# A change to a kernel

A Trainium2 kernel in raw Bass. Each change is traced through the code before it is run; then its result is given, and at the end why.

## The inputs

The reference program's inputs, by name, type and shape:

~~~text
L0_attn_x: float32 [4, 1024, 128]
L0_attn_w_qkv: float32 [128, 384]
L0_attn_b_qkv: float32 [384]
L0_attn_w_out: float32 [128, 128]
L0_attn_b_out: float32 [128]
L0_ffn_gate_w: float32 [16, 128]
L0_ffn_gate_bias: float32 [16]
L0_ffn_Wg: float32 [16, 64, 128]
L0_ffn_Wu: float32 [16, 64, 128]
L0_ffn_Wd: float32 [16, 128, 64]
L0_ffn_Ws_g: float32 [128, 128]
L0_ffn_Ws_u: float32 [128, 128]
L0_ffn_Ws_d: float32 [128, 128]
~~~

## The kernel

This version passes the check below. Parts that the changes do not touch are left out, as marked.

~~~python
import itertools
from contextlib import ExitStack
import concourse.bass as bass
from concourse import mybir
F32 = mybir.dt.float32
F32R = mybir.dt.float32r
F16 = mybir.dt.float16
BF16 = mybir.dt.bfloat16
ALU = mybir.AluOpType
ACT = mybir.ActivationFunctionType
AX_X = mybir.AxisListType.X
P = 128
B, S, D = 4, 1024, 128
H, HD = 16, 8
HG = H // 4
HEADS = (1, 2, 3, 0)
GLOBAL = HG - 1
WINDOW = 32
BLK = 32
NBLK = S // BLK
CH = 512
NCH = S // CH
TPC = CH // P
NT = S // P
BPC = CH // BLK
LOC = CH // (2 * BLK)
E, TOPK, NGRP, TOPG = 16, 4, 4, 2
I = 64
EP = E // 2
NUP = EP + 1
ROUTE_SCALE = 2.5
LN_EPS = 1e-5
Q_SCALE = float(HD) ** -0.5
QTR = 256
ATT, EXP = (0, 1, 2), (3, 4, 5)
ACC, Y = 6, 7
BANKS = 8
LAG_PV = 4
LAG_DOWN = 3
NPROB = 6
NHID = 5
NWT = 3
SPLIT_PAIR = 6
MAX_BEFORE = 1
MAX_BEHIND = 2
CTX0 = 26
CTX1 = 38
ROUTE_PARTS = 7
C32 = {"ident": 128, "vmask": HG * BLK, "eye32": BLK, "onerow": 1, "lower": NGRP * NGRP, "win": 2 * BLK, "win0": 2 * BLK}
C16 = {"q_a": HG * P, "q_b": HG * P, "k_a": HG * P, "k_b": HG * P, "negmax": P, "eye": P}
CBF = {"identb": 128, "win": CH, "win0": CH}
def fields(sizes):
    at, out = 0, {}
    for name, n in sizes.items():
        out[name] = (at, at + n)
        at += n
    return out, at
def global_tiles():
    return [(j, c, max(BLK * j, CH * c), CH * (c + 1) - max(BLK * j, CH * c))
            for c in range(NCH) for j in range(BPC * (c + 1))]
def global_max_tiles():
    return [(j, c, min(CH, BLK * (j + 1) - CH * c)) for j in range(NBLK) for c in range(j // BPC + 1)]
GT, GM = global_tiles(), global_max_tiles()
CUT = BPC
SCORES = [NBLK // LOC] * (HG - 1) + [len(GT)]
SCORES_BEFORE = [sum(SCORES[:g]) for g in range(HG + 1)]
MAXES = [NBLK // LOC] * (HG - 1) + [len(GM)]
COST = {"up": 1920, "down": 860, "q": 640, "k": 2688, "v": 350, "vn": 860, "qsel": 516, "ksel": 516,
        "qfull": 600, "score": 500, "max": 510, "pv": 180, "proj": 2580, "outT": 365, "xT": 430, "gate": 2580,
        "cwT": 602, "route": 1120, "stats": 2500, "ln": 1500, "pads": 1560, "kpads": 1105, "ctx": 1300,
        "norm": 2000, "weights": 1200}
COLUMN = {"score": 0.54, "max": 0.9, "pv": 2.7}
PAUSES = {"pads": 10, "maxdone": 2500, "global0": 2500, "global1": 2500, "xT": 450, "q": 1547, "qk": 2600,
          "route": 450, "cwT": 1116, "out": 2, "z": 1750, "experts": 3, "second": 3, "routing": 3, "values": 3,
          "rest": 1275, "ctx": 5, "early": 2486}
def pause(name):
    return ("pause", PAUSES[name])
def cost(s):
    kind = s[0]
    if kind == "pause":
        return s[1]
    if kind in COLUMN and s[1] == GLOBAL:
        return 60 + (GM if kind == "max" else GT)[s[2]][-1] * COLUMN[kind]
    return COST.get(kind, 0)
def merged(a, b):
    at_a, at_b = sum(map(cost, a)) or 1, sum(map(cost, b)) or 1
    out, i, done_a, done_b = [], 0, 0, 0
    for step in a:
        while i < len(b) and (done_b + cost(b[i]) / 2) / at_b <= done_a / at_a:
            done_b += cost(b[i])
            out.append(b[i])
            i += 1
        out.append(step)
        done_a += cost(step)
    return out + b[i:]
WEIGHT_TILES = [("weights", kind, lo, min(lo + 4, NUP)) for kind in range(3) for lo in range(0, NUP, 4)]
def prepare_steps():
    return ([("xT", 0), ("xT", 1), pause("xT"), ("gate",)]
            + merged([pause("q"), ("q", 0), ("k", 0), ("q", 1), ("k", 1), pause("qk")] + heads_ready(0) + [pause("route")],
                     [pause("routing")] + [("route", i) for i in range(ROUTE_PARTS)]))
def value_steps():
    return [step for c in range(NCH) for step in [("vn", c)] + [("v", c, i) for i in range(4)]]
def heads_ready(g):
    maxes = [("max", g, n) for n in range(MAXES[g])]
    half = CUT if g == GLOBAL else MAXES[g] // 2
    return ([("qsel", g, c) for c in range(NCH)] + [("ksel", g, c) for c in range(NCH)] + [("pads", g), pause("pads")]
            + maxes[:half] + [("maxdone", g, 0), ("kpads", g)] + maxes[half:] + [("maxdone", g, 1)])
def operands(g):
    return [("qfull", g, c) for c in range(NCH)]
def run_steps(g, first=0, last=None):
    out, last = [], SCORES[g] if last is None else last
    for n in range(first, last + LAG_PV):
        if n < last:
            out.append(("score", g, n))
        if n >= first + LAG_PV:
            out.append(("pv", g, n - LAG_PV))
    return out
def expert_steps(c):
    out = []
    for t in range(NUP + LAG_DOWN):
        if 1 <= t <= NUP:
            out.append(("times", c, t - 1))
        if t < NUP:
            out.append(("up", c, t))
        if t >= LAG_DOWN:
            out.append(("down", c, t - LAG_DOWN))
    return out
def gate_steps(c):
    return [("z", c), pause("z"), ("z2", c)]
FIRST_EXPERTS = expert_steps(0) + gate_steps(0)
SPLIT = FIRST_EXPERTS.index(("up", 0, SPLIT_PAIR))
def output_steps():
    return [("ctx", 1, 0), pause("ctx"), ("ctx", 1, 1), ("proj", 0), ("mul", 0), ("proj", 1), ("mul", 1), ("outT", 0), ("outT", 1)]
def batch_steps(more):
# ... lines 135 to 141 left out
    local += merged(run_steps(GLOBAL - 1), ready[:cut] + [pause("global0")]) + [("norm", GLOBAL - 1, 0)]
    local += ready[cut:cut + MAX_BEFORE] + [("qfull", GLOBAL, 0)] + ready[cut + MAX_BEFORE:cut + MAX_BEFORE + MAX_BEHIND]
    local += merged(run_steps(GLOBAL, 0, CUT), ready[cut + MAX_BEFORE + MAX_BEHIND:] + [pause("global1"), ("qfull", GLOBAL, 1)])
    rest = run_steps(GLOBAL, CUT) + [("norm", GLOBAL, 1)]
    rest[CTX0:CTX0] = [("ctx", 0, 0)]
    rest[CTX1:CTX1] = [("ctx", 0, 1)]
    rest = [("norm", GLOBAL, 0), pause("rest")] + rest
    before = merged(local, FIRST_EXPERTS[SPLIT:] + [pause("second")] + expert_steps(1) + gate_steps(1))
# ... lines 150 to 178 left out
    def add(self, tile, bank, signalled):
        self.place[tile] = (bank, self.fills[bank], self.empties[bank])
        self.fills[bank] += signalled
        self.empties[bank] += 1
FIRST = Section([("stats",), ("fill", 0), ("ln", 0), ("ln", 1), ("setup",), ("small",)]
                + merged(prepare_steps(), [("fill", 1)] + WEIGHT_TILES) + [("vbias",), ("ones",)]
                + [("cwT", c) for c in range(NCH)] + merged(value_steps(), FIRST_EXPERTS[:SPLIT]))
BODY = Section(batch_steps(True))
LAST = Section(batch_steps(False))
class At:
    def __init__(self, section, b):
        self.section, self.b, self.steps = section, b, section.steps
        self.next = 0 if section is FIRST else b + 1
    def of(self, step):
        return self.next if step in FIRST_EXPERTS[:SPLIT] else self.b
    def bank(self, tile):
        return self.section.place[tile][0]
    def filled(self, tile):
        bank, fills, _ = self.section.place[tile]
        if self.section is FIRST:
            return fills + 1
        return self.b * BODY.fills[bank] + (FIRST.fills[bank] + fills + 1)
    def free(self, tile):
        bank, _, empties = self.section.place[tile]
        if self.section is FIRST:
            return empties + 1
        return self.b * BODY.empties[bank] + (FIRST.empties[bank] + empties + 1)
    def taken(self, tile):
        return self.free(tile) + 1
def build(nc, x, w_qkv, b_qkv, w_out, b_out, gate_w, gate_bias, Wg, Wu, Wd, Ws_g, Ws_u, Ws_d,
          c32, c16, out):
    with ExitStack() as ctx:
        def sb(name, shape, dt=F32):
            return ctx.enter_context(nc.sbuf_tensor(name, shape, dt))
        def sem(name):
            return ctx.enter_context(nc.semaphore(name))
        banks = [ctx.enter_context(nc.psum_tensor(f"bank{i}", [P, CH], F32)) for i in range(BANKS)]
# ... lines 216 to 219 left out
        def const32(name):
            return k32[:, f32at[name][0]:f32at[name][1]]
        def const16(name, g=0):
            return k16[:, f16at[name][0] + g * P:f16at[name][0] + (g + 1) * P]
        def constbf(name):
            return kbf[:, bfat[name][0]:bfat[name][1]]
        ident = const32("ident")
        vmask = const32("vmask").rearrange("p (g c) -> p g c", g=HG)
        stage = sb("stage", [P, 3, NUP, P])
        up_hi = sb("up_hi", [P, 2, NUP, P], F32R)
        up_lo = sb("up_lo", [P, 2, NUP, P], F32R)
        down_w = sb("down_w", [P, NUP, P])
# ... lines 232 to 242 left out
        gb = sb("gb", [P, E])
        pairsel = sb("pairsel", [96, EP, P], F32R)
        repeat = sb("repeat", [P, 4, P], F32R)
        vn_hi = sb("vn_hi", [P, CH], F32R)
        vn_lo = sb("vn_lo", [P, CH], F32R)
        half = sb("half", [P, NT])
        xin = sb("xin", [P, NT, D])
        xres = sb("xres", [P, NT, D])
# ... lines 251 to 258 left out
        xl = sb("xl", [P, S], F32R)
        qkh = sb("qkh", [P, 2, S], F16)
        qkl = sb("qkl", [P, 2, S], F16)
        vbd = sb("vbd", [P, NBLK, HG, 2 * BLK])
        qtmp = sb("qtmp", [P, S], F16)
        qpad = sb("qpad", [P, NBLK, 4, BLK], F16)
        qall = sb("qall", [P, 2, S], F16)
        kall = sb("kall", [P, 2, S], F16)
        kpad = sb("kpad", [P, 2, NBLK, 4, BLK], F16)
        mxp = sb("mxp", [P, 2, NBLK])
        maxd = sb("maxd", [P, NBLK, BLK], F16)
        prob = stage[:].rearrange("p k t m -> p (k t m)")[:, 0:NPROB * CH].rearrange("p (n q) -> p n q", n=NPROB)
        ctxT = sb("ctxT", [P, S])
        denT = sb("denT", [P, S])
        sT = sb("sT", [P, S])
# ... lines 274 to 297 left out
        filled = [sem(f"bank{i}_filled") for i in range(BANKS)]
        emptied = [sem(f"bank{i}_emptied") for i in range(BANKS)]
        k32_loaded = sem("k32_loaded")
        wqkv_loaded = sem("wqkv_loaded")
        k16_loaded = sem("k16_loaded")
        consts_ready = sem("consts_ready")
        hi_ready = sem("hi_ready")
        vn_hi_ready = sem("vn_hi_ready")
        cw_hi_ready = sem("cw_hi_ready")
        small_loaded = sem("small_loaded")
        weights_loaded = [sem(f"{name}_loaded") for name in ("gates", "ups", "downs")]
        fills_ready = sem("fills_ready")
# ... lines 310 to 321 left out
        kpad_ready = sem("kpad_ready")
        max_ready = sem("max_ready")
        maxd_ready = sem("maxd_ready")
        pv_done = sem("pv_done")
# ... lines 326 to 335 left out
        def chunk(c):
            return slice(CH * c, CH * (c + 1))
        def sections(eng, walk):
            walk(At(FIRST, 0))
            with eng.Fori(0, B - 1) as b:
                walk(At(BODY, b))
            walk(At(LAST, B - 1))
        def all_taken(eng, at, tiles, own=None):
            last = {at.bank(tile): tile for tile in tiles}
            for bank, tile in last.items():
                if bank != own:
                    eng.wait_ge(emptied[bank], at.taken(tile))
# ... lines 348 to 359 left out
            def of_batch(v, b):
                return v[b] if isinstance(b, int) else v[bass.ds(b, 1)].rearrange("a p t d -> p (a t) d")
            def batch(at):
                b = at.b
                if at.section is BODY:
                    sp.wait_ge(xl_ready, NCH * b + NCH)
                    sp.dma_start(xin[:], of_batch(x_v, b + 1)).then_inc(x_loaded, 16)
                for c in range(NCH):
                    sp.wait_ge(stored[c], 16 * b + 16)
                sp.dma_start(xres[:], of_batch(x_v, b)).then_inc(xres_loaded, 16)
                for c in range(NCH):
                    sp.wait_ge(emptied[at.bank(("outT", c))], at.taken(("outT", c)))
                    sp.dma_start(of_batch(out_v, b)[:, TPC * c:TPC * (c + 1), :], xres[:, TPC * c:TPC * (c + 1), :])\
                        .then_inc(stored[c], 16)
# ... lines 374 to 379 left out
        def _(pe):
            def fill(at, tile):
                pe.wait_ge(emptied[at.bank(tile)], at.free(tile))
                return banks[at.bank(tile)]
            def done(at, tile, ins):
                ins.then_inc(filled[at.bank(tile)], 1)
            def parts3(ps, w_hi, w_lo, x_hi, x_lo):
                pe.matmul(ps[:], w_hi, x_hi, start=True, stop=False)
                pe.matmul(ps[:], w_lo, x_hi, start=False, stop=False)
                return pe.matmul(ps[:], w_hi, x_lo, start=False, stop=True)
            def quarters(t, spans):
                out = []
                for j, q0, col, cols in spans:
                    q = q0
                    while q < q0 + cols:
                        to = min(q0 + cols, (q // QTR + 1) * QTR)
                        out.append((t, j, q // QTR, q, col + q - q0, to - q))
                        q = to
                return out
            def walk(at):
                b, opened = at.b, set()
                for s in at.steps:
# ... lines 402 to 444 left out
                    elif kind == "v":
                        c, i = s[1], s[2]
                        if i == 0:
                            pe.wait_ge(emptied[at.bank(("vn", c))], at.taken(("vn", c)))
                        ps = fill(at, s)
                        pe.matmul(ps[:], repeat[:, i, :], vn_hi[:], start=True, stop=False)
                        done(at, s, pe.matmul(ps[:], repeat[:, i, :], vn_lo[:], start=False, stop=True))
                    elif kind == "gate":
                        tiles = [("xT", i) for i in range(NCH)] + ([("small",)] if at.section is FIRST else [])
                        all_taken(pe, at, tiles, at.bank(s))
# ... lines 455 to 514 left out
                    elif kind == "score":
                        g, n = s[1], s[2]
                        if n == 0 and g != GLOBAL:
                            all_taken(pe, at, [("qfull", g, i) for i in range(NCH)], at.bank(s))
                        elif g == GLOBAL and n in (0, CUT):
                            all_taken(pe, at, [("qfull", g, int(n == CUT))], at.bank(s))
                        if n == 0:
                            pe.wait_ge(kpad_ready, b * HG + (g + 1))
                        ps = fill(at, s)
                        if g == GLOBAL:
                            j, c, q0, cols = GT[n]
                            diag = q0 == BLK * j
                            ins = pe.matmul(ps[:, 0:cols], kpad[:, g % 2, j, :, :], qall[:, g % 2, q0:q0 + cols],
                                            start=True, stop=not diag, skip_group_check=True)
                            if diag:
                                ins = pe.matmul(ps[:, 0:BLK], constbf("identb"), constbf("win")[:, 0:BLK],
                                                start=False, stop=True, skip_group_check=True)
                        else:
                            pe.matmul(ps[:], constbf("identb"), constbf("win"), start=True, stop=False,
                                      skip_group_check=True)
# ... lines 535 to 541 left out
                    elif kind == "pv":
                        g, n = s[1], s[2]
                        half = int(g == GLOBAL and n >= CUT)
                        sums = ("acc", g, half)
                        if n == CUT * half:
                            fill(at, sums)
                            opened = set()
                        acc = banks[at.bank(sums)]
                        if g == GLOBAL:
                            j, c, q0, cols = GT[n]
                            pieces = quarters(SCORES_BEFORE[g] + n, [(j, q0, 0, cols)])
                        elif n % 2 == 0:
                            continue
                        else:
# ... lines 556 to 559 left out
                        tile = ("score", g, n)
                        pe.wait_ge(emptied[at.bank(tile)], at.taken(tile))
                        for t, j, qt, q, col, cols in pieces:
                            r, o = 64 * (qt % 2), QTR * (qt // 2 - half) + q % QTR
                            ins = pe.matmul(acc[r:r + 64, o:o + cols], vbd[:, j, HEADS[g], :], prob[:, t % NPROB, col:col + cols],
                                            start=r not in opened, stop=False, skip_group_check=True)
                            opened.add(r)
                        ins.then_inc(pv_done, 1 if g == GLOBAL else 2)
                    elif kind == "proj":
                        c = s[1]
                        pe.wait_ge(ctx_ready, b * 2 * NCH + (2 * c + 2))
# ... lines 571 to 608 left out
        def _(act):
# ... lines 610 to 615 left out
            def walk(at):
                b = at.b
                for s in at.steps:
                    kind = s[0]
                    if kind == "setup":
# ... lines 621 to 624 left out
                            act.activation(tile[:, 1:LOC], const32("win").unsqueeze(1).broadcast_to([P, LOC - 1, 2 * BLK]), ACT.Copy)
# ... lines 626 to 628 left out
                        act.activation(pairsel[:].rearrange("p t (e i) -> p (t e) i", e=2),
                                       const32("eye32")[0:96, 0:E].unsqueeze(2).broadcast_to([96, E, I]), ACT.Copy, scale=0.5)\
                            .then_inc(consts_ready, 1)
                        continue
                    if kind == "ones":
                        act.wait_ge(k32_loaded, 16)
                        act.activation(vbd[:, :, :, BLK:2 * BLK].rearrange("p j g c -> p j (g) c"),
                                       vmask.unsqueeze(1).broadcast_to([P, NBLK, HG, BLK]), ACT.Copy).then_inc(consts_ready, 1)
                        continue
                    if kind == "weights":
                        k, lo, hi = s[1], s[2], s[3]
# ... lines 640 to 669 left out
                    if kind == "norm":
                        g, c = s[1], s[2]
                        done = SCORES_BEFORE[g] + CUT if g == GLOBAL and c == 0 else SCORES_BEFORE[g + 1]
                        act.wait_ge(pv_done, b * SCORES_BEFORE[HG] + done)
                        acc, heads = banks[at.bank(("acc", g, c))], slice(32 * HEADS[g], 32 * HEADS[g] + 32)
                        for u in range(2):
                            for part, to in enumerate((ctxT, denT)):
                                r = 64 * u + 32 * part
                                if g == GLOBAL:
                                    q = CH * c + QTR * u
                                    ins = act.activation(to[heads, q:q + QTR], acc[r:r + 32, 0:QTR], ACT.Copy)
                                else:
                                    ins = act.activation(to[heads, :].rearrange("p (v u q) -> p u v q", u=2, q=QTR)[:, u],
                                                         acc[r:r + 32, :].rearrange("p (v q) -> p v q", q=QTR), ACT.Copy)
                        ins.then_inc(emptied[at.bank(("acc", g, c))], 1)
                        continue
                    if kind in ("vn", "cwT"):
                        act.wait_ge(filled[at.bank(s)], at.filled(s))
                        if kind == "vn":
                            act.activation(vn_hi[:], banks[at.bank(s)][:], ACT.Copy).then_inc(vn_hi_ready, 1)
                        else:
                            act.activation(cwT[0:E, chunk(s[1])], banks[at.bank(s)][0:E, :], ACT.Copy).then_inc(cw_hi_ready, 1)
                        continue
                    if kind not in ("xT", "q", "k", "gate", "qsel", "ksel", "qfull", "score", "proj"):
# ... lines 694 to 715 left out
                    elif kind == "qfull":
                        act.activation(qall[:, s[1] % 2, chunk(s[2])], ps[:], ACT.Copy).then_inc(freed, 1)
                    elif kind == "score":
                        g, n = s[1], s[2]
                        t = SCORES_BEFORE[g] + n
                        cols = GT[n][3] if g == GLOBAL else CH
                        if t >= NPROB:
                            act.wait_ge(pv_done, b * SCORES_BEFORE[HG] + (t - NPROB + 1))
                        act.activation(prob[:, t % NPROB, 0:cols], ps[:, 0:cols], ACT.Exp).then_inc(freed, 1)
                    elif kind == "proj":
                        act.activation(sT[:, chunk(s[1])], ps[:], ACT.Identity, bias=bs[:], scale=0.5).then_inc(freed, 1)
            sections(act, walk)
        @block.vector
        def _(dve):
            def credits():
                for r in emptied:
                    dve.sem_inc(r, 1)
                for st in stored:
                    dve.sem_inc(st, 16)
                dve.memset(ones_row[:], 1.0).then_inc(small_ready, 1)
                dve.memset(qpad[:], 0.0)
            def setup():
                dve.wait_ge(wqkv_loaded, 16)
                dve.tensor_copy(wqk_hi[:], wqkv[:, 0:2 * D])
                dve.drain()
                dve.tensor_tensor(wqk_lo[:], wqkv[:, 0:2 * D], wqk_hi[:].bitcast(F32), ALU.subtract)\
                    .then_inc(small_ready, 1)
            def tt(out_, a, b_, op):
                return dve.tensor_tensor(out_, a, b_, op)
            def ts(out_, a, s1, s2, op0, op1=None):
                return dve.tensor_scalar(out_, a, s1, s2, op0, op1) if op1 else dve.tensor_scalar(out_, a, s1, s2, op0)
            def routing(part):
                def over(a, shape, axis):
                    return a.unsqueeze(axis).broadcast_to(shape)
                NG = [P, NT, NGRP, NGRP]
# ... lines 751 to 829 left out
            def walk(at):
# ... lines 831 to 833 left out
                for s in at.steps:
# ... lines 835 to 869 left out
                    elif kind in ("maxdone", "kpads"):
                        g = s[1]
                        if kind == "maxdone":
                            if g != GLOBAL or s[2] == 0:
                                continue
                            dve.drain()
                            tt(mxp[:, 0, BPC:NBLK], mxp[:, 0, BPC:NBLK], mxp[:, 1, BPC:NBLK], ALU.max).then_inc(max_ready, 1)
                            continue
                        all_taken(dve, at, [("ksel", g, i) for i in range(NCH)])
                        for h in range(4):
                            r = slice(32 * h, 32 * h + 32)
                            ins = dve.tensor_copy(kpad[r, g % 2, :, h, :], kall[r, g % 2, :].rearrange("p (j q) -> p j q", q=BLK))
                        ins.then_inc(kpad_ready, 1)
                    elif kind == "fill":
                        dve.memset(kpad[:, s[1]], 0.0)
# ... lines 885 to 889 left out
                    elif kind == "route":
                        if s[1] == 0:
                            dve.wait_ge(emptied[at.bank(("gate",))], at.taken(("gate",)))
                        routing(s[1])
                    elif kind == "ctx":
                        c, q = s[1], CH * s[1] + QTR * s[2]
                        sums = ("acc", GLOBAL, c)
                        dve.wait_ge(emptied[at.bank(sums)], at.taken(sums))
                        dve.reciprocal(denT[:, q:q + QTR], denT[:, q:q + QTR]).then_inc(rec_ready, 1)
                    elif kind == "z":
                        c = s[1]
# ... lines 901 to 925 left out
                    elif kind in ("weights", "small", "vbias", "vn", "v", "cwT", "max", "outT"):
# ... lines 927 to 937 left out
                        elif kind == "vbias":
                            ts(bs[:], ps[:, 0:1], bo, 0.5, ALU.add, ALU.mult).then_inc(freed, 1)
                        elif kind == "vn":
                            dve.wait_ge(vn_hi_ready, at.next * NCH + s[1] + 1)
                            tt(vn_lo[:], ps[:], vn_hi[:].bitcast(F32), ALU.subtract).then_inc(freed, 1)
                        elif kind == "v":
                            c, i = s[1], s[2]
                            tt(vbd[:].rearrange("p (t i) g c -> p i t g c", i=4)[:, i, TPC * c:TPC * (c + 1), :, 0:BLK],
                               ps[:].rearrange("p (j g c) -> p j g c", j=4, g=HG),
                               vmask.unsqueeze(1).broadcast_to([P, 4, HG, BLK]), ALU.mult).then_inc(freed, 1)
                        elif kind == "cwT":
                            c = s[1]
                            dve.wait_ge(cw_hi_ready, at.next * NCH + c + 1)
                            tt(cwT[32:32 + E, chunk(c)], ps[0:E, :], cwT[0:E, chunk(c)].bitcast(F32), ALU.subtract).then_inc(freed, 1)
                        elif kind == "max":
                            g, n = s[1], s[2]
# ... lines 954 to 967 left out
        def _(pool):
            def walk(at):
                b = at.b
                if at.section is FIRST:
                    pool.memset(half[:], -0.5)
                    pool.memset(pre[:], 0.0)
                    pool.memset(k96, 0.0).then_inc(fills_ready, 1)
                    pool.drain()
                for s in at.steps:
                    kind = s[0]
                    if kind == "stats":
                        pool.wait_ge(var_ready, at.next + 1)
                        pool.tensor_tensor(y0[:], ve[:], half[:], ALU.pow).then_inc(pow_ready, 1)
                    elif kind == "xT":
                        c = s[1]
# ... lines 983 to 990 left out
                    elif kind == "maxdone":
                        g, c = s[1], s[2]
                        if g == GLOBAL and c == 1:
                            pool.wait_ge(max_ready, b + 1)
                        else:
                            tile = ("max", g, CUT - 1 if g == GLOBAL else MAXES[g] // 2 * (c + 1) - 1)
                            pool.wait_ge(emptied[at.bank(tile)], at.taken(tile))
                        blocks = slice(BPC * c, BPC * (c + 1))
                        pool.tensor_tensor(maxd[:, blocks, :], mxp[:, 0, blocks].unsqueeze(2).broadcast_to([P, BPC, BLK]),
# ... lines 1000 to 1020 left out
_INS = ["L0_attn_x", "L0_attn_w_qkv", "L0_attn_b_qkv", "L0_attn_w_out", "L0_attn_b_out", "L0_ffn_gate_w",
        "L0_ffn_gate_bias", "L0_ffn_Wg", "L0_ffn_Wu", "L0_ffn_Wd", "L0_ffn_Ws_g", "L0_ffn_Ws_u", "L0_ffn_Ws_d"]
_OUTS = [((B, S, D), "float32")]
def constants():
    import numpy as np
    rows, cols = np.arange(P)[:, None], np.arange(P)[None, :]
    head, r = rows // BLK, rows % BLK
    f32 = {
        "ident": rows == cols,
        "vmask": np.tile(head == np.arange(BLK)[None, :] // HD, (1, HG)),
# ... lines 1031 to 1033 left out
    f32 |= {
        "lower": np.tile((np.arange(NGRP)[None, :] < np.arange(NGRP)[:, None]).reshape(1, -1), (P, 1)),
    }
    feature_head, dim = rows // HD, rows % HD
    def select(g, groups):
        out = np.zeros((P, P), bool)
        for part in groups:
            out |= cols == (feature_head - 4 * g) * BLK + part * HD + dim
        return out & (feature_head // 4 == g)
# ... lines 1043 to 1049 left out
    def packed(parts, sizes, dtype):
        return np.concatenate([np.asarray(parts[n]).astype(dtype) for n in sizes], 1)
    return {"c32": packed(f32, C32, np.float32),
            "c16": packed(f16, C16, np.float16)}
def kernel(**inputs):
# ... lines 1055 to 1060 left out
    for name, a in [(n, _np.ascontiguousarray(inputs[n])) for n in _INS] + list(constants().items()):
        arrays[f"in_{name}_dram"] = a
        args.append(nc.dram_tensor(f"in_{name}_dram", a.shape, _mybir.dt.from_np(a.dtype), kind="ExternalInput").ap())
    for i, (shape, dtype) in enumerate(_OUTS):
        dt = _mybir.dt.from_np(_np.dtype(dtype))
        args.append(nc.dram_tensor(f"out_{i}_dram", shape, dt, kind="ExternalOutput").ap())
# ... lines 1067 to 1071 left out
~~~

## The check

Each version is built for the chip and then run in the instruction-level simulator with its race detector on. The run must end, and the outputs must be finite and agree with the reference within bounds. A version can fail by a data race, a semaphore race, a deadlock, NaN or inf, wrong values, a read of memory that it has not written, or a refusal by the build. The simulator fills memory that was never written with NaN and refuses most reads of bytes that still belong to an earlier tile. The race detector takes semaphore waits and drains, with what follows from them, as order. Queue order serves between TensorE's matmuls and transposes, except in the row-tile case below; on another engine it does not order a compute instruction's write after an earlier compute instruction's read, whatever the distance. It also counts as data races, when nothing orders them, two engines on one PSUM bank and 32-partition quadrant, reads included; two matmuls from different row tiles of one tiling mode into one bank and quadrant; and two Pool instructions in which different Q7 cores both read or both write the same 16 partitions, the cores being counted from each operand's start partition. A wait on an engine's compute instruction covers its earlier compute instructions. Most reads of SBUF or PSUM bytes last written under another tensor's name are refused, padding included.

## Change 1, to the kernel above

~~~diff
--- before.py
+++ after.py
@@ -14,6 +14,7 @@
 H, HD = 16, 8
 HG = H // 4
 HEADS = (1, 2, 3, 0)
+GHEADS = 4
 GLOBAL = HG - 1
 WINDOW = 32
 BLK = 32
@@ -37,12 +38,13 @@
 BANKS = 8
 LAG_PV = 4
 LAG_DOWN = 3
-NPROB = 6
+NPROB = 8
 NHID = 5
 NWT = 3
 SPLIT_PAIR = 6
 MAX_BEFORE = 1
 MAX_BEHIND = 2
+FOLD0 = 3
 CTX0 = 26
 CTX1 = 38
 ROUTE_PARTS = 7
@@ -56,20 +58,21 @@
         at += n
     return out, at
 def global_tiles():
-    return [(j, c, max(BLK * j, CH * c), CH * (c + 1) - max(BLK * j, CH * c))
-            for c in range(NCH) for j in range(BPC * (c + 1))]
+    return [(j, h, c, max(P * j, CH * c), CH * (c + 1) - max(P * j, CH * c))
+            for c in range(NCH) for j in range(TPC * (c + 1)) for h in range(GHEADS)]
 def global_max_tiles():
     return [(j, c, min(CH, BLK * (j + 1) - CH * c)) for j in range(NBLK) for c in range(j // BPC + 1)]
 GT, GM = global_tiles(), global_max_tiles()
-CUT = BPC
+CUT = GHEADS * TPC
+MAX_CUT = BPC
 SCORES = [NBLK // LOC] * (HG - 1) + [len(GT)]
 SCORES_BEFORE = [sum(SCORES[:g]) for g in range(HG + 1)]
 MAXES = [NBLK // LOC] * (HG - 1) + [len(GM)]
 COST = {"up": 1920, "down": 860, "q": 640, "k": 2688, "v": 350, "vn": 860, "qsel": 516, "ksel": 516,
         "qfull": 600, "score": 500, "max": 510, "pv": 180, "proj": 2580, "outT": 365, "xT": 430, "gate": 2580,
         "cwT": 602, "route": 1120, "stats": 2500, "ln": 1500, "pads": 1560, "kpads": 1105, "ctx": 1300,
-        "norm": 2000, "weights": 1200}
-COLUMN = {"score": 0.54, "max": 0.9, "pv": 2.7}
+        "norm": 700, "fold": 900, "weights": 1200}
+COLUMN = {"score": 0.54, "max": 0.9, "pv": 0.6}
 PAUSES = {"pads": 10, "maxdone": 2500, "global0": 2500, "global1": 2500, "xT": 450, "q": 1547, "qk": 2600,
           "route": 450, "cwT": 1116, "out": 2, "z": 1750, "experts": 3, "second": 3, "routing": 3, "values": 3,
           "rest": 1275, "ctx": 5, "early": 2486}
@@ -102,7 +105,7 @@
     return [step for c in range(NCH) for step in [("vn", c)] + [("v", c, i) for i in range(4)]]
 def heads_ready(g):
     maxes = [("max", g, n) for n in range(MAXES[g])]
-    half = CUT if g == GLOBAL else MAXES[g] // 2
+    half = MAX_CUT if g == GLOBAL else MAXES[g] // 2
     return ([("qsel", g, c) for c in range(NCH)] + [("ksel", g, c) for c in range(NCH)] + [("pads", g), pause("pads")]
             + maxes[:half] + [("maxdone", g, 0), ("kpads", g)] + maxes[half:] + [("maxdone", g, 1)])
 def operands(g):
@@ -142,7 +145,8 @@
     local += merged(run_steps(GLOBAL - 1), ready[:cut] + [pause("global0")]) + [("norm", GLOBAL - 1, 0)]
     local += ready[cut:cut + MAX_BEFORE] + [("qfull", GLOBAL, 0)] + ready[cut + MAX_BEFORE:cut + MAX_BEFORE + MAX_BEHIND]
     local += merged(run_steps(GLOBAL, 0, CUT), ready[cut + MAX_BEFORE + MAX_BEHIND:] + [pause("global1"), ("qfull", GLOBAL, 1)])
-    rest = run_steps(GLOBAL, CUT) + [("norm", GLOBAL, 1)]
+    rest = run_steps(GLOBAL, CUT) + [("norm", GLOBAL, 1), ("fold", 1)]
+    rest[FOLD0:FOLD0] = [("fold", 0)]
     rest[CTX0:CTX0] = [("ctx", 0, 0)]
     rest[CTX1:CTX1] = [("ctx", 0, 1)]
     rest = [("norm", GLOBAL, 0), pause("rest")] + rest
@@ -225,7 +229,8 @@
             return kbf[:, bfat[name][0]:bfat[name][1]]
         ident = const32("ident")
         vmask = const32("vmask").rearrange("p (g c) -> p g c", g=HG)
-        stage = sb("stage", [P, 3, NUP, P])
+        stage_flat = sb("stage", [P, max(3 * NUP * P, NPROB * CH)])
+        stage = stage_flat[:, 0:3 * NUP * P].rearrange("p (k t m) -> p k t m", k=3, t=NUP)
         up_hi = sb("up_hi", [P, 2, NUP, P], F32R)
         up_lo = sb("up_lo", [P, 2, NUP, P], F32R)
         down_w = sb("down_w", [P, NUP, P])
@@ -243,8 +248,8 @@
         gb = sb("gb", [P, E])
         pairsel = sb("pairsel", [96, EP, P], F32R)
         repeat = sb("repeat", [P, 4, P], F32R)
-        vn_hi = sb("vn_hi", [P, CH], F32R)
-        vn_lo = sb("vn_lo", [P, CH], F32R)
+        vn_hi = sb("vn_hi", [P, TPC, GLOBAL * BLK], F32R)
+        vn_lo = sb("vn_lo", [P, TPC, GLOBAL * BLK], F32R)
         half = sb("half", [P, NT])
         xin = sb("xin", [P, NT, D])
         xres = sb("xres", [P, NT, D])
@@ -259,7 +264,11 @@
         xl = sb("xl", [P, S], F32R)
         qkh = sb("qkh", [P, 2, S], F16)
         qkl = sb("qkl", [P, 2, S], F16)
-        vbd = sb("vbd", [P, NBLK, HG, 2 * BLK])
+        vbd = sb("vbd", [P, NBLK, GLOBAL, 2 * BLK])
+        vg = sb("vg", [P, NT, GHEADS, BLK])
+        sums = sb("sums", [P, CH])
+        foldsel = sb("foldsel", [P, 2 * BLK])
+        causal = sb("causal", [P, P], BF16)
         qtmp = sb("qtmp", [P, S], F16)
         qpad = sb("qpad", [P, NBLK, 4, BLK], F16)
         qall = sb("qall", [P, 2, S], F16)
@@ -267,7 +276,7 @@
         kpad = sb("kpad", [P, 2, NBLK, 4, BLK], F16)
         mxp = sb("mxp", [P, 2, NBLK])
         maxd = sb("maxd", [P, NBLK, BLK], F16)
-        prob = stage[:].rearrange("p k t m -> p (k t m)")[:, 0:NPROB * CH].rearrange("p (n q) -> p n q", n=NPROB)
+        prob = stage_flat[:, 0:NPROB * CH].rearrange("p (n q) -> p n q", n=NPROB)
         ctxT = sb("ctxT", [P, S])
         denT = sb("denT", [P, S])
         sT = sb("sT", [P, S])
@@ -303,6 +312,8 @@
         consts_ready = sem("consts_ready")
         hi_ready = sem("hi_ready")
         vn_hi_ready = sem("vn_hi_ready")
+        fold_ready = sem("fold_ready")
+        sums_ready = sem("sums_ready")
         cw_hi_ready = sem("cw_hi_ready")
         small_loaded = sem("small_loaded")
         weights_loaded = [sem(f"{name}_loaded") for name in ("gates", "ups", "downs")]
@@ -447,8 +458,9 @@
                         if i == 0:
                             pe.wait_ge(emptied[at.bank(("vn", c))], at.taken(("vn", c)))
                         ps = fill(at, s)
-                        pe.matmul(ps[:], repeat[:, i, :], vn_hi[:], start=True, stop=False)
-                        done(at, s, pe.matmul(ps[:], repeat[:, i, :], vn_lo[:], start=False, stop=True))
+                        used = ps[:, 0:TPC * GLOBAL * BLK]
+                        pe.matmul(used, repeat[:, i, :], vn_hi[:].rearrange("p t d -> p (t d)"), start=True, stop=False)
+                        done(at, s, pe.matmul(used, repeat[:, i, :], vn_lo[:].rearrange("p t d -> p (t d)"), start=False, stop=True))
                     elif kind == "gate":
                         tiles = [("xT", i) for i in range(NCH)] + ([("small",)] if at.section is FIRST else [])
                         all_taken(pe, at, tiles, at.bank(s))
@@ -518,17 +530,19 @@
                             all_taken(pe, at, [("qfull", g, i) for i in range(NCH)], at.bank(s))
                         elif g == GLOBAL and n in (0, CUT):
                             all_taken(pe, at, [("qfull", g, int(n == CUT))], at.bank(s))
-                        if n == 0:
-                            pe.wait_ge(kpad_ready, b * HG + (g + 1))
+                        if n == 0 and g != GLOBAL:
+                            pe.wait_ge(kpad_ready, b * GLOBAL + (g + 1))
+                        if n == 0 and g == GLOBAL:
+                            pe.wait_ge(fold_ready, 1)
                         ps = fill(at, s)
                         if g == GLOBAL:
-                            j, c, q0, cols = GT[n]
-                            diag = q0 == BLK * j
-                            ins = pe.matmul(ps[:, 0:cols], kpad[:, g % 2, j, :, :], qall[:, g % 2, q0:q0 + cols],
+                            j, h, c, q0, cols = GT[n]
+                            r, diag = slice(BLK * h, BLK * (h + 1)), q0 == P * j
+                            ins = pe.matmul(ps[:, 0:cols], kall[r, g % 2, P * j:P * (j + 1)], qall[r, g % 2, q0:q0 + cols],
                                             start=True, stop=not diag, skip_group_check=True)
                             if diag:
-                                ins = pe.matmul(ps[:, 0:BLK], constbf("identb"), constbf("win")[:, 0:BLK],
-                                                start=False, stop=True, skip_group_check=True)
+                                ins = pe.matmul(ps[:, 0:P], constbf("identb"), causal[:], start=False, stop=True,
+                                                skip_group_check=True)
                         else:
                             pe.matmul(ps[:], constbf("identb"), constbf("win"), start=True, stop=False,
                                       skip_group_check=True)
@@ -542,14 +556,23 @@
                     elif kind == "pv":
                         g, n = s[1], s[2]
                         half = int(g == GLOBAL and n >= CUT)
-                        sums = ("acc", g, half)
+                        total = ("acc", g, half)
                         if n == CUT * half:
-                            fill(at, sums)
+                            fill(at, total)
                             opened = set()
-                        acc = banks[at.bank(sums)]
+                        acc = banks[at.bank(total)]
                         if g == GLOBAL:
-                            j, c, q0, cols = GT[n]
-                            pieces = quarters(SCORES_BEFORE[g] + n, [(j, q0, 0, cols)])
+                            if GT[n][1] != GHEADS - 1:
+                                continue
+                            tile = ("score", g, n)
+                            pe.wait_ge(emptied[at.bank(tile)], at.taken(tile))
+                            for m in range(n - GHEADS + 1, n + 1):
+                                j, h, c, q0, cols = GT[m]
+                                ins = pe.matmul(acc[BLK * h:BLK * (h + 1), q0 - CH * c:q0 - CH * c + cols], vg[:, j, h, :],
+                                                prob[:, (SCORES_BEFORE[g] + m) % NPROB, 0:cols],
+                                                start=(j == 0), stop=False, skip_group_check=True)
+                            ins.then_inc(pv_done, GHEADS)
+                            continue
                         elif n % 2 == 0:
                             continue
                         else:
@@ -560,11 +583,16 @@
                         tile = ("score", g, n)
                         pe.wait_ge(emptied[at.bank(tile)], at.taken(tile))
                         for t, j, qt, q, col, cols in pieces:
-                            r, o = 64 * (qt % 2), QTR * (qt // 2 - half) + q % QTR
-                            ins = pe.matmul(acc[r:r + 64, o:o + cols], vbd[:, j, HEADS[g], :], prob[:, t % NPROB, col:col + cols],
+                            r, o = 64 * (qt % 2), QTR * (qt // 2) + q % QTR
+                            ins = pe.matmul(acc[r:r + 64, o:o + cols], vbd[:, j, HEADS[g] - 1, :], prob[:, t % NPROB, col:col + cols],
                                             start=r not in opened, stop=False, skip_group_check=True)
                             opened.add(r)
-                        ins.then_inc(pv_done, 1 if g == GLOBAL else 2)
+                        ins.then_inc(pv_done, 2)
+                    elif kind == "fold":
+                        c = s[1]
+                        pe.wait_ge(sums_ready, b * NCH + (c + 1))
+                        ps = fill(at, s)
+                        done(at, s, pe.matmul(ps[0:2 * BLK, :], foldsel[:], sums[:], start=True, stop=True))
                     elif kind == "proj":
                         c = s[1]
                         pe.wait_ge(ctx_ready, b * 2 * NCH + (2 * c + 2))
@@ -633,7 +661,7 @@
                     if kind == "ones":
                         act.wait_ge(k32_loaded, 16)
                         act.activation(vbd[:, :, :, BLK:2 * BLK].rearrange("p j g c -> p j (g) c"),
-                                       vmask.unsqueeze(1).broadcast_to([P, NBLK, HG, BLK]), ACT.Copy).then_inc(consts_ready, 1)
+                                       vmask[:, 0:GLOBAL].unsqueeze(1).broadcast_to([P, NBLK, GLOBAL, BLK]), ACT.Copy).then_inc(consts_ready, 1)
                         continue
                     if kind == "weights":
                         k, lo, hi = s[1], s[2], s[3]
@@ -672,21 +700,33 @@
                         done = SCORES_BEFORE[g] + CUT if g == GLOBAL and c == 0 else SCORES_BEFORE[g + 1]
                         act.wait_ge(pv_done, b * SCORES_BEFORE[HG] + done)
                         acc, heads = banks[at.bank(("acc", g, c))], slice(32 * HEADS[g], 32 * HEADS[g] + 32)
+                        if g == GLOBAL:
+                            act.activation(sums[:], acc[:], ACT.Copy).then_inc(sums_ready, 1)
+                            act.sem_inc(emptied[at.bank(("acc", g, c))], 1)
+                            continue
                         for u in range(2):
                             for part, to in enumerate((ctxT, denT)):
                                 r = 64 * u + 32 * part
-                                if g == GLOBAL:
-                                    q = CH * c + QTR * u
-                                    ins = act.activation(to[heads, q:q + QTR], acc[r:r + 32, 0:QTR], ACT.Copy)
-                                else:
-                                    ins = act.activation(to[heads, :].rearrange("p (v u q) -> p u v q", u=2, q=QTR)[:, u],
-                                                         acc[r:r + 32, :].rearrange("p (v q) -> p v q", q=QTR), ACT.Copy)
+                                ins = act.activation(to[heads, :].rearrange("p (v u q) -> p u v q", u=2, q=QTR)[:, u],
+                                                     acc[r:r + 32, :].rearrange("p (v q) -> p v q", q=QTR), ACT.Copy)
                         ins.then_inc(emptied[at.bank(("acc", g, c))], 1)
+                        continue
+                    if kind == "fold":
+                        c, heads = s[1], slice(32 * HEADS[GLOBAL], 32 * HEADS[GLOBAL] + 32)
+                        act.wait_ge(filled[at.bank(s)], at.filled(s))
+                        act.activation(denT[heads, chunk(c)], banks[at.bank(s)][BLK:2 * BLK, :], ACT.Copy)
+                        act.activation(ctxT[heads, chunk(c)], banks[at.bank(s)][0:BLK, :], ACT.Copy)\
+                            .then_inc(emptied[at.bank(s)], 1)
                         continue
                     if kind in ("vn", "cwT"):
                         act.wait_ge(filled[at.bank(s)], at.filled(s))
                         if kind == "vn":
-                            act.activation(vn_hi[:], banks[at.bank(s)][:], ACT.Copy).then_inc(vn_hi_ready, 1)
+                            tile = banks[at.bank(s)][:].rearrange("p (t d) -> p t d", d=D)
+                            act.activation(vn_hi[:], tile[:, :, BLK:D], ACT.Copy)
+                            if at.section is FIRST and s[1] == 0:
+                                act.wait_ge(fills_ready, 2)
+                            act.activation(vg[:, TPC * s[1]:TPC * (s[1] + 1), :, 0:HD],
+                                           tile[:, :, 0:BLK].rearrange("p t (h d) -> p t h d", d=HD), ACT.Copy).then_inc(vn_hi_ready, 1)
                         else:
                             act.activation(cwT[0:E, chunk(s[1])], banks[at.bank(s)][0:E, :], ACT.Copy).then_inc(cw_hi_ready, 1)
                         continue
@@ -718,7 +758,7 @@
                     elif kind == "score":
                         g, n = s[1], s[2]
                         t = SCORES_BEFORE[g] + n
-                        cols = GT[n][3] if g == GLOBAL else CH
+                        cols = GT[n][-1] if g == GLOBAL else CH
                         if t >= NPROB:
                             act.wait_ge(pv_done, b * SCORES_BEFORE[HG] + (t - NPROB + 1))
                         act.activation(prob[:, t % NPROB, 0:cols], ps[:, 0:cols], ACT.Exp).then_inc(freed, 1)
@@ -875,6 +915,8 @@
                             dve.drain()
                             tt(mxp[:, 0, BPC:NBLK], mxp[:, 0, BPC:NBLK], mxp[:, 1, BPC:NBLK], ALU.max).then_inc(max_ready, 1)
                             continue
+                        if g == GLOBAL:
+                            continue
                         all_taken(dve, at, [("ksel", g, i) for i in range(NCH)])
                         for h in range(4):
                             r = slice(32 * h, 32 * h + 32)
@@ -893,8 +935,7 @@
                         routing(s[1])
                     elif kind == "ctx":
                         c, q = s[1], CH * s[1] + QTR * s[2]
-                        sums = ("acc", GLOBAL, c)
-                        dve.wait_ge(emptied[at.bank(sums)], at.taken(sums))
+                        dve.wait_ge(emptied[at.bank(("fold", c))], at.taken(("fold", c)))
                         dve.reciprocal(denT[:, q:q + QTR], denT[:, q:q + QTR]).then_inc(rec_ready, 1)
                     elif kind == "z":
                         c = s[1]
@@ -939,12 +980,13 @@
                             ts(bs[:], ps[:, 0:1], bo, 0.5, ALU.add, ALU.mult).then_inc(freed, 1)
                         elif kind == "vn":
                             dve.wait_ge(vn_hi_ready, at.next * NCH + s[1] + 1)
-                            tt(vn_lo[:], ps[:], vn_hi[:].bitcast(F32), ALU.subtract).then_inc(freed, 1)
+                            tt(vn_lo[:], ps[:].rearrange("p (t d) -> p t d", d=D)[:, :, BLK:D], vn_hi[:].bitcast(F32), ALU.subtract)\
+                                .then_inc(freed, 1)
                         elif kind == "v":
                             c, i = s[1], s[2]
                             tt(vbd[:].rearrange("p (t i) g c -> p i t g c", i=4)[:, i, TPC * c:TPC * (c + 1), :, 0:BLK],
-                               ps[:].rearrange("p (j g c) -> p j g c", j=4, g=HG),
-                               vmask.unsqueeze(1).broadcast_to([P, 4, HG, BLK]), ALU.mult).then_inc(freed, 1)
+                               ps[:, 0:TPC * GLOBAL * BLK].rearrange("p (j g c) -> p j g c", j=TPC, g=GLOBAL),
+                               vmask[:, 0:GLOBAL].unsqueeze(1).broadcast_to([P, TPC, GLOBAL, BLK]), ALU.mult).then_inc(freed, 1)
                         elif kind == "cwT":
                             c = s[1]
                             dve.wait_ge(cw_hi_ready, at.next * NCH + c + 1)
@@ -972,9 +1014,29 @@
                     pool.memset(half[:], -0.5)
                     pool.memset(pre[:], 0.0)
                     pool.memset(k96, 0.0).then_inc(fills_ready, 1)
+                    pool.memset(causal[:], 0.0)
+                    pool.memset(vg[:], 0.0)
+                    pool.drain()
+                    pool.memset(vg[:, :, :, HD:2 * HD], 1.0).then_inc(fills_ready, 1)
                     pool.drain()
                 for s in at.steps:
                     kind = s[0]
+                    if kind == "ones":
+                        pool.drain()
+                        for h in range(1, P // BLK):
+                            pool.memset(causal[BLK * h:BLK * (h + 1), 0:BLK * h], -1e30)
+                            pool.drain()
+                        pool.wait_ge(k32_loaded, 16)
+                        for h in range(P // BLK):
+                            r = slice(BLK * h, BLK * (h + 1))
+                            pool.tensor_copy(causal[r, r], const32("win")[r, 0:BLK])
+                            pool.drain()
+                        heads = ident.rearrange("p (h d) -> p h d", d=BLK)
+                        for part in range(2):
+                            ins = pool.tensor_copy(foldsel[:, BLK * part:BLK * (part + 1)].rearrange("p (h d) -> p h d", d=HD),
+                                                   heads[:, :, HD * part:HD * (part + 1)])
+                        ins.then_inc(fold_ready, 1)
+                        continue
                     if kind == "stats":
                         pool.wait_ge(var_ready, at.next + 1)
                         pool.tensor_tensor(y0[:], ve[:], half[:], ALU.pow).then_inc(pow_ready, 1)
@@ -993,7 +1055,7 @@
                         if g == GLOBAL and c == 1:
                             pool.wait_ge(max_ready, b + 1)
                         else:
-                            tile = ("max", g, CUT - 1 if g == GLOBAL else MAXES[g] // 2 * (c + 1) - 1)
+                            tile = ("max", g, MAX_CUT - 1 if g == GLOBAL else MAXES[g] // 2 * (c + 1) - 1)
                             pool.wait_ge(emptied[at.bank(tile)], at.taken(tile))
                         blocks = slice(BPC * c, BPC * (c + 1))
                         pool.tensor_tensor(maxd[:, blocks, :], mxp[:, 0, blocks].unsqueeze(2).broadcast_to([P, BPC, BLK]),
~~~

### Trace

1. Hunks in order.
- Constants: GHEADS=4, NPROB 6→8, FOLD0=3.
- `global_tiles` yields (j,h,c,q0,cols) over 128-key tiles. CUT becomes GHEADS*TPC, and MAX_CUT=BPC.
- COST and COLUMN change weights only. `heads_ready` uses MAX_CUT.
- `rest` gains ("fold",0) and ("fold",1).
- `stage_flat` grows, and `stage` and `prob` become views of it.
- vn_hi/vn_lo shrink to [P,4,96] and vbd to three groups. New buffers: vg, sums, foldsel, causal. New semaphores: fold_ready, sums_ready.
- PE: `v` uses 384 columns; the global score reads kall and causal; the global pv works in groups of four; a fold matmul is added.
- ACT: ones, norm, fold, vn and score change. DVE: the global kpads is dropped; ctx, vn and v change. Pool: fills, causal, foldsel and the MAX_CUT tile change.

2. Counts. Chunk 0 has 4 j × 4 h = 16 tiles and chunk 1 has 8 × 4 = 32, so len(GT)=48 and CUT=16. The old code had 16+32 with CUT=BPC=16. SCORES_BEFORE stays 0,4,8,12,60. `cost` reads `[-1]`, which is still cols. GM keeps its 3-tuples, and its cut of 16 is MAX_CUT. The counts agree.

3. Does the prob ring of 8 deadlock with pv in groups of four? ACT exp at t waits `pv_done >= b*60+t-7`. For global n (t=12+n) that needs tile n-8 consumed. Its group ends no later than n-5, and `run_steps` emits that pv right after score n-1 at the latest. For n=11 the group 0..3 is needed, and pv 3 follows score 7. For n=47, tile 39 ends its own group, and pv 39 follows score 43. With three ATT banks, PE score n needs an earlier exp (n-3 where scores stand back to back), which asks for no later group. At n=0 the wait is 5, and group 2's pv steps have raised the count to 12. The last increment brings it to 60. The next batch starts at t=0 with no wait, but ACT's `norm` for (GLOBAL,1) already waited for b*60+60. No cycle, and no slot is overwritten early.

4. Space, in bytes per partition: stage +2560 (4096-3456 floats), vn_hi/vn_lo -1024, vbd -8192, vg +4096, sums +2048, foldsel +256, causal +256. The sum is 0, so there is no growth.

5. Could slots 6 and 7 of prob read unwritten bytes? Exp writes 0:cols and the global pv reads 0:cols; local tiles write all 512. Slot 6 overlaps the tail of stage's third weight, in the same way that slot 5 overlapped that weight before. The weight-step reads are partly left out, so the order there rests on PE reaching the scores after them.

6. Score operands. `kall[r,1,P*j:P*(j+1)]` and `qall[r,1,q0:...]` both start at partition 32h, with K=32 and fp16. The Trainium skill's TensorE page allows start partitions 0/32/64/96. The output is 128 keys by cols ≤ 512, one bank. The kpads copy was verbatim from kall rows, so the per-head contraction is the same. Who orders PE after ACT's write of kall, now that the global kpad_ready wait is gone? `all_taken(... ("qfull", g, 0))` waits for an ACT instruction that follows both ksel steps in ACT's list. If that bank is the score's own, `fill` waits for it. This closes on that line.

7. kpad_ready is incremented for g=0,1,2 only, and PE waits for b*3+g+1: 1,2,3 in batch 0, and 12 at most in batch 3. DVE's `continue` for GLOBAL matches. Later overwrites of kall[1] come with ksel of group 1 of the next batch, whose filled bank follows the global scores on PE.

8. Row tiles: the K=32 score matmul and then the K=128 `identb` matmul write one bank. Is that two row tiles of one mode? The first uses a 32-row tile and the second the whole array, so the modes differ, and matmuls complete in program order. Consecutive heads are separate tiles; reuse of a bank goes through emptied. The check's row-tile case is of one tiling mode, so this pair falls outside it if the modes are read right here; some risk stays.

9. Mask. causal is 0; rows 32h.. with columns below 32h get -1e30; each diagonal 32×32 block copies win. That is key > query masked. diag is true for j=0..3 in chunk 0 and j=4..7 in chunk 1; in chunk 1 with j<4, q0=512 differs from 128j. Unmasked keys lie at or before the query's own block, which the maxima cover. The values stay finite.

10. Global pv. `acc[32h:32h+32, ...]` has M=32 and K=128, a column tile per quadrant. `start=(j==0)` occurs once per quadrant and chunk and covers 512 columns (q0=0 or 512). Later j accumulate on set bits. The wait on tile n (h=3) covers the exps of the three earlier heads, which are ACT's earlier instructions.

11. vg. ACT writes columns 0:8, and Pool writes zeros, drains, and writes ones in 8:16. ACT waits `fills_ready, 2` before its first vg write. PE's path goes through vn_hi_ready, DVE's emptied for vn, then `v`. The next batch's vn write follows PE's vn fill; the placement is partly left out in batch_steps. vbd's rewrite already needed v steps after the last pv, but vn comes one step earlier, so a small uncertainty remains.

12. Local V: features 32:128 give groups 0..2, and HEADS[g]-1 gives 0,1,2. 4×3×32=384 matches `used`. vmask[:, 0:GLOBAL] fits. PE, ACT and DVE stay ordered on the vn bank by vn_hi_ready, now on ACT's second read.

13. `act.sem_inc(emptied[...])` after the copy to sums. It is a sequencer instruction, and the Trainium skill's PSUM page warns that such an increment can fire while the engine instruction is in flight. Can PE refill ACC too early? The next accumulator fill is at pv 16, into bank Y; ACC itself is next filled at the next batch's first pv. `rest` holds scores 16,17,18, then fold 0 at index 3, then scores 19,20, then pv 16. fold 0 waits `sums_ready >= b*2+1`, attached to the activation itself. After norm 1, fold 1 waits b*2+2 before any later acc fill. The early increment alone lets nothing through. An earlier increment of that semaphore was already waited for by PE before the pv that ACT then awaited, so the increments are ordered too.

14. sums reuse: ACT's fold 0 step waits for filled of the fold matmul before norm 1 overwrites sums; fold 1 does the same for the next batch. foldsel[32h+8part+d, 32part+8h+d]=1 maps V sums to rows 0..31 and denominators to 32..63. ACT copies both into partitions 0..31. DVE ctx waits emptied of fold, on ACT's last copy. ctx at 26 and 38 comes after fold at 3. The bank for fold is chosen in left-out Section code, which the diff does not alter.

15. Pool. causal and vg memsets follow k96 with no drain between. If k96 started off partition 0, it would already clash with the full-width half memset before it, which also has no drain; so the cores match. Each shifted-partition operation in `ones` is bracketed by drains. The two foldsel copies start at 0 on disjoint columns. fold_ready on the last covers causal, and PE waits for it at every global n=0. k32_loaded is awaited before win and ident are read.

16. Forecast: no fault follows from the printed lines. The riskiest access is the refill of ACC behind `act.sem_inc`, closed by `pe.wait_ge(sums_ready, b * NCH + (c + 1))` in fold, which precedes the next batch's first pv. Remaining doubt lies in the mixed row tiling and in left-out bank placement. A pass is expected.

Verdict before the run: it passes the check (chance of passing: 73 in 100).

### Result

The version passed the check. It also gave the right result on a Trainium2 chip.

## Why change 1 passed

A near version failed with a data race:

~~~text
RaceCondition: Single-core race (core 0)
WRITE(vg) without proper synchronization with prior op WRITE(vg) which is Pool instruction #18, but this WRITE is only synchronized with Pool instructions through #15.
Prior Instruction I-5188 :  PL Memset out=[dt.float32@vg_set:[[1024, 128], [1, 1024]]] mode=Const constant=0 
Current Instruction I-2864 : ACT Activation out=[dt.float32@vg_set:[[1024, 128], [32, 16], [1, 8]]] in=[dt.float32@bank1_set:[[512, 128], [128, 4], [1, 32]], 0, 1, 0] func=ActivationFunctionType.Copy  update:S[vn_hi_ready]++1
~~~

From that version to this one:

~~~diff
--- before.py
+++ after.py
@@ -724,4 +724,6 @@
                             tile = banks[at.bank(s)][:].rearrange("p (t d) -> p t d", d=D)
                             act.activation(vn_hi[:], tile[:, :, BLK:D], ACT.Copy)
+                            if at.section is FIRST and s[1] == 0:
+                                act.wait_ge(fills_ready, 2)
                             act.activation(vg[:, TPC * s[1]:TPC * (s[1] + 1), :, 0:HD],
                                            tile[:, :, 0:BLK].rearrange("p t (h d) -> p t h d", d=HD), ACT.Copy).then_inc(vn_hi_ready, 1)
@@ -1013,18 +1015,21 @@
                     pool.memset(pre[:], 0.0)
                     pool.memset(k96, 0.0).then_inc(fills_ready, 1)
+                    pool.memset(causal[:], 0.0)
+                    pool.memset(vg[:], 0.0)
+                    pool.drain()
+                    pool.memset(vg[:, :, :, HD:2 * HD], 1.0).then_inc(fills_ready, 1)
                     pool.drain()
                 for s in at.steps:
                     kind = s[0]
                     if kind == "ones":
-                        pool.memset(vg[:], 0.0)
-                        pool.memset(causal[:], 0.0)
                         pool.drain()
-                        pool.memset(vg[:, :, :, HD:2 * HD], 1.0)
                         for h in range(1, P // BLK):
                             pool.memset(causal[BLK * h:BLK * (h + 1), 0:BLK * h], -1e30)
+                            pool.drain()
                         pool.wait_ge(k32_loaded, 16)
                         for h in range(P // BLK):
                             r = slice(BLK * h, BLK * (h + 1))
                             pool.tensor_copy(causal[r, r], const32("win")[r, 0:BLK])
+                            pool.drain()
                         heads = ident.rearrange("p (h d) -> p h d", d=BLK)
                         for part in range(2):
~~~

The place most likely to break is `vg`, which two engines write. Pool clears the whole tensor with `pool.memset(vg[:], 0.0)` and puts ones in columns 8 to 15; ACT's `vn` step puts V in columns 0 to 7. A late clear would erase V. The order rests on `act.wait_ge(fills_ready, 2)`: the second increment sits on the ones memset, which follows a `pool.drain()` after the clear. `vn_hi_ready`, then DVE's emptying of the `vn` bank, carries that order on to PE.

The near version cleared `vg` inside Pool's `ones` step, and ACT had no wait there. Standing earlier in the step list orders nothing across engines. The message names the pair: the zero Memset I-5188 (Pool #18) and ACT's copy I-2864 into 16 runs of 8, with ACT synchronized only through Pool #15. The Trainium skill's overview gives the rule that engines run in parallel and are ordered only by semaphores. On a chip that race could lose V (not run).

Of the drains added in `ones`, the one behind the last `causal` copy guards another hazard, Q7 cores counted from different start partitions: the `foldsel` copies behind it start at 0 and cover the same partitions. The message does not show it, and no run isolates it.

`ACC` is safe because PE's fold waits `sums_ready`, attached to the activation, before the next batch's first `pv` refills it.

The trace in hindsight. The forecast was right. Step 11 decided it: it found the clear, the drain, the ones memset and `fills_ready, 2` before ACT's first `vg` write. The sums recount: space change 0 bytes, wait of 5 at global n=0, 12 at most on `kpad_ready`. Step 16 ranked the `ACC` refill as riskiest, while the near failure lay in `vg`. Steps 3 (three `ATT` banks), 5, 11 (next batch's `vn`), 14 (fold's bank) and 15 (`k96`'s start partition) rested partly on left-out lines. The simulator pass settles for the checker the mixed 32-row and full-row matmuls of step 8 and the placement doubts; the one chip run gave the right result, which does not prove an order.

To carry over. When a change has one engine clear a new buffer and another fill part of it, find the semaphore wait that puts the fill after the clear; the order of steps in a shared list does not order two engines.
